# A change to a kernel

A Trainium2 kernel in raw Bass. Each change is traced through the code before it is run; then its result is given, and at the end why.

## The inputs

From the reference program:

~~~python
kernel_name = 'mk_recurrent_d2_jaxref_r8_2ba5a2'
~~~

The reference program's inputs, by name, type and shape:

~~~text
L0_attn_x: float32 [2, 1024, 128]
L0_attn_Wq: float32 [128, 128]
L0_attn_bq: float32 [128]
L0_attn_Wk: float32 [128, 128]
L0_attn_bk: float32 [128]
L0_attn_Wv: float32 [128, 128]
L0_attn_bv: float32 [128]
L0_attn_Wp: float32 [128, 128]
L0_attn_bp: float32 [128]
L0_attn_bias_table: float32 [249, 16]
L0_attn_temperature: float32 [1]
L0_ffn_router_w: float32 [8, 128]
L0_ffn_expert_bias: float32 [8]
L0_ffn_w1: float32 [8, 256, 128]
L0_ffn_w3: float32 [8, 256, 128]
L0_ffn_w2: float32 [8, 128, 256]
L0_ffn_sw1: float32 [2, 256, 128]
L0_ffn_sw3: float32 [2, 256, 128]
L0_ffn_sw2: float32 [2, 128, 256]
L1_attn_W_Q: float32 [128, 128]
L1_attn_W_K: float32 [128, 128]
L1_attn_W_V: float32 [128, 128]
L1_attn_W_O: float32 [128, 128]
L1_ffn_ln1_w: float32 [128]
L1_ffn_ln1_b: float32 [128]
L1_ffn_ln2_w: float32 [128]
L1_ffn_ln2_b: float32 [128]
L1_ffn_smha_sim: float32 [128, 8]
L1_ffn_smha_gates: float32 [8]
L1_ffn_q_proj: float32 [8, 128, 128]
L1_ffn_k_proj: float32 [8, 128, 128]
L1_ffn_v_proj: float32 [8, 128, 128]
L1_ffn_o_proj: float32 [8, 128, 128]
L1_ffn_moe_sim: float32 [128, 8]
L1_ffn_moe_gates: float32 [8]
L1_ffn_w1: float32 [8, 128, 128]
L1_ffn_w2: float32 [8, 128, 128]
~~~

## The kernel

This version passes the check below. Parts that the changes do not touch are left out, as marked.

~~~python
import math
from contextlib import ExitStack
import concourse.bass as bass
from concourse import mybir
F32 = mybir.dt.float32
BF16 = mybir.dt.bfloat16
F32R = mybir.dt.float32r
ALU = mybir.AluOpType
ACT = mybir.ActivationFunctionType
AX = mybir.AxisListType
P = 128
C = 128
BATCH, SEQ = 2, 1024
TOK = BATCH * SEQ
NT = TOK // P
NC = TOK // 512
# ... lines 17 to 19 left out
GROUPS = BATCH * NG
KT = SEQ // P
PARTS = 3
PAIRS = HG // 2
HALVES = 2 * GROUPS
# ... lines 25 to 29 left out
EXP = 8
# ... lines 31 to 73 left out
        for n, what in enumerate(s_units(layer, H)):
# ... lines 75 to 85 left out
def s_plan(layer):
    stream, ends = s_stream(layer)
    marks = [min(stands_before(layer, H, ends), len(stream)) if H + 1 < HALVES else len(stream) for H in range(HALVES)]
    plan = []
    for H in range(HALVES):
        part = stream[marks[H]:marks[H + 1] if H + 1 < HALVES else len(stream)]
# ... lines 92 to 94 left out
        for what in part:
# ... lines 96 to 98 left out
            here[i].append(what)
            done += cost(what)
        if layer == 1 and H == COMB_HALF:
            here[2].append(("C",))
        plan.append(here)
    return stream[:marks[0]], plan
def ring_of(layer):
    first, plan = s_plan(layer)
    place, n = {}, 0
    for what in first + [w for H in plan for step in H for w in step]:
        if what[0] != "K":
            place[what] = n
# ... lines 111 to 120 stand in the diff
        if n == plan["hs"]:
            order.extend([("hs", 2 * b), ("hs", 2 * b + 1)])
        if n == plan["z"]:
            order.extend([("z", 2 * b), ("z", 2 * b + 1)])
# ... lines 125 to 136 stand in the diff
    ctx = ExitStack()
    with ctx:
        def sb(name, shape, dt=F32):
            return ctx.enter_context(nc.sbuf_tensor(name, shape, dt))
        def sem(name):
            return ctx.enter_context(nc.semaphore(name))
        def dram(name, shape, dt):
            return nc.dram_tensor(name, shape, dt).ap()
        q_dram = [dram(f"q_dram{l}", (GROUPS * HG, ROWS, SEQ), BF16) for l in range(2)]
        k_dram = [dram(f"k_dram{l}", (GROUPS * HG, TROWS, SEQ), BF16) for l in range(2)]
        sum_dram = [dram(f"sum_dram{l}", (HALVES, HG, 512), F32) for l in range(2)]
# ... lines 148 to 150 left out
        def bank(n, lo=0, hi=512):
            return PS[:, n * 512 + lo:n * 512 + hi]
        xT = sb("xT", [P, TOK])
        xnT = sb("xnT", [P, TOK])
        n1T = sb("n1T", [P, TOK])
        ident = sb("ident", [P, P])
# ... lines 157 to 174 left out
        small = sb("small", [P, 10, NT])
# ... lines 176 to 184 left out
        with ExitStack() as over:
# ... lines 186 to 194 left out
            w12_hi = part("w12_hi", 8)
# ... lines 196 to 200 left out
        fw = sb("fw", [P, 6 * 1024])
# ... lines 202 to 210 left out
        V = at(64, 8).rearrange("p (g k c) -> p g k c", g=GROUPS, k=KT)
        sT1 = at(64, 8)
        Vst = at(72, 8).rearrange("p (s k j c) -> p s k j c", s=2, k=KT, j=HG)
# ... lines 214 to 217 left out
        xtok = at(32, 8).rearrange("p (t c) -> p t c", t=NT)
        ztok = at(40, 8).rearrange("p (t c) -> p t c", t=NT)
        zz = at(132, 8).rearrange("p (t c) -> p t c", t=NT)
        lrow = at(140, 2)
        q32, k32 = at(80, 8), at(88, 8)
        qsp = bf(100, 12).rearrange("p (a t) -> p a t", a=PARTS)
# ... lines 224 to 232 stand in the diff
                    tmp[:, 512 + 64 * b:512 + 64 * b + 64].rearrange("p (e t) -> p e t", e=EXP)]
            return [tmp[:, k * 128:(k + 1) * 128].rearrange("p (t e) -> p t e", e=EXP) for k in range(4)] + [
                tmp[:, 512:640].rearrange("p (e t) -> p e t", e=EXP)]
        stats = gate_tmp[:, 640:736].rearrange("p (t n) -> p t n", t=NT)
        tblr = at(124, 5)[0:HEADS, 0:REL]
        dfull = at(124, 5)[0:HEADS, 256:256 + DREV]
        dpart = at(124, 5)[0:HEADS, 640:1216].bitcast(BF16).rearrange("h (a n) -> h a n", a=PARTS)
        cwb = at(100, 16).rearrange("p (s t) -> p s t", s=2)
        fw0 = fw[:, 0:1536].rearrange("p (s n) -> p s n", s=2)
        fa = fw[:, 2048:3072].rearrange("p (s n) -> p s n", s=2)
        fg = fw[:, 3072:5120].rearrange("p (s n) -> p s n", s=4)
        x_r = [x_hi, x_lo]
        g_r = [g_hi_lo[:, 2048 * h:2048 * (h + 1)].rearrange("p (s n) -> p s n", s=4) for h in range(2)]
# ... lines 246 to 252 stand in the diff
        Xe = [at(72, 4), at(76, 4)]
        Xe_r = [e_hi_lo[:, h * TOK:(h + 1) * TOK].rearrange("p (s t) -> p s t", s=2) for h in range(2)]
        P1 = [at(108, 4), at(128, 4)]
        vtok = [at(96, 4).rearrange("p (k c) -> p k c", k=KT), at(140, 4).rearrange("p (k c) -> p k c", k=KT)]
        qT, kT, vT = [at(100, 4), fw[:, 0:1024]], [at(104, 4), fw[:, 1024:2048]], [at(108, 4), fw[:, 2048:3072]]
        attnT = at(112, 8)
        hsT = at(120, 8)
        PT = [at(132, 8).rearrange("p (k q) -> p k q", k=KT // 2), at(80, 16).rearrange("p (k q) -> p k q", k=KT)]
        Xo = at(72, 8).rearrange("p (s t) -> p s t", s=4)
# ... lines 262 to 268 stand in the diff
        gg = at(72, 8).rearrange("p (s t) -> p s t", s=4)
        otok = at(72, 8).rearrange("p (t c) -> p t c", t=NT)
        bq, bk, bp = cols[:, 0:1], cols[:, 1:2], cols[:, 2:3]
        ln_w = [cols[:, 3:4], cols[:, 5:6]]
        ln_b = [cols[:, 4:5], cols[:, 6:7]]
        temp, qscale = cols[:, 7:8], cols[:, 8:9]
        x_in = [sem(f"x_in{c}") for c in range(NC)]
# ... lines 276 to 278 left out
        var_ready, rstd_ready = sem("var_ready"), sem("rstd_ready")
# ... lines 280 to 285 left out
        qk_stored = [[sem(f"qk_stored{l}{b}") for b in range(BATCH)] for l in range(2)]
# ... lines 287 to 303 left out
        rw_in = [sem(f"rw_in{e}") for e in range(EXP)]
        x_made, x_used, x_ev, vt_ps, vt_ev = (sem(n) for n in ("x_made", "x_used", "x_ev", "vt_ps", "vt_ev"))
        s1_ps, s1_max, s1_exp, s1_p, turn_full, o1_ps, o1_ev = (sem(n) for n in (
            "s1_ps", "s1_max", "s1_exp", "s1_p", "turn_full", "o1_ps", "o1_ev"))
        turn_free = [sem(f"turn_free{n}") for n in range(2)]
        ew_split, ehi_made, elo_made, n2hi_made, n2lo_made, mw_hi, mw_split = (sem(n) for n in (
            "ew_split", "ehi_made", "elo_made", "n2hi_made", "n2lo_made", "mw_hi", "mw_split"))
        ox_made, ox_used, hs_ev = sem("ox_made"), sem("ox_used"), sem("hs_ev")
# ... lines 312 to 330 left out
        def turn_bank(what, lo=0, hi=512):
            return bank(4 + TURN[what] % 2, lo, hi)
        def wait_turn(eng, what):
            eng.wait_ge(turn_full, TURN[what] + 1)
# ... lines 335 to 338 left out
        def chunk(n):
            return slice(512 * n, 512 * (n + 1))
        def ffn_experts(eng, expert, chain=None, per=0):
# ... lines 342 to 354 left out
        def _(sp):
# ... lines 356 to 381 left out
            def store_qk(l, b):
# ... lines 383 to 390 left out
                for row, parts in K_ROWS:
                    for n in range(parts):
                        dst = bass.AP(tensor=k_dram[l].tensor, offset=(b * HEADS * TROWS + (row + n) * HD) * SEQ,
                                      ap=[[TROWS * SEQ, HEADS], [SEQ, HD], [1, SEQ]])
                        sp.dma_start(dst, ksp[:, n, b * SEQ:(b + 1) * SEQ]).then_inc(qk_stored[l][b], 16)
# ... lines 396 to 488 left out
            sp.wait_ge(drev_stored, 16 * PARTS * BATCH)
# ... lines 490 to 505 left out
            def proj_weights(n, name):
                if n == 0:
                    sp.wait_ge(att[0]["r_done"], HALVES)
                    sp.wait_ge(y_ev, NC)
                sp.dma_start(fw[:, n * 1024:(n + 1) * 1024].rearrange("p (e c) -> p e c", e=EXP),
                             a["L1_ffn_" + name].rearrange("e c h -> c e h")).then_inc(fw_in, 16)
            rows = [comb_dram[n].rearrange("(e t) k -> e (t k)", e=EXP) for n in (1, 2)]
            def load_rw(n, *experts):
                for e in experts:
                    sp.dma_start(rwb[e], rows[n][e].partition_broadcast(P)).then_inc(rw_in[e], 16)
            def comb_out():
                sp.wait_ge(att[1]["ring_free"], place[1]["C",] + 1)
# ... lines 518 to 528 left out
            sp.wait_ge(att[1]["st_ps"], HG * steps_before(1, HALVES))
            load_rw(0, 6, 7)
            sp.wait_ge(fw_in, 16 * 4)
            sp.wait_ge(att[1]["r_done"], HALVES)
            proj_weights(4, "w1")
            proj_weights(5, "w2")
            for b in range(BATCH):
                wait_read(sp, ("comb", b))
# ... lines 537 to 539 left out
                sp.wait_ge(ox_made, 16 * (b + 1))
                rows_b = comb_dram[2].rearrange("(b e t) k -> b e (t k)", b=BATCH, e=EXP)[b]
                for e in range(EXP):
                    sp.dma_start(rwb[e][:, b * SEQ:(b + 1) * SEQ], rows_b[e].partition_broadcast(P)).then_inc(rw_in[e], 16)
# ... lines 544 to 547 left out
            sp.wait_ge(stored, 16 * NC)
        @block.gpsimd
        def _(pool):
# ... lines 551 to 578 left out
            def attention(l):
# ... lines 580 to 586 left out
                def max_parts(H):
# ... lines 588 to 600 left out
                    g.tensor_tensor(part[2], rest, part[1], ALU.subtract).then_inc(A["mp_ready"], 1)
                def normalise(H):
                    G, h = H // 2, H % 2
                    pool.wait_ge(A["rb_in"], 16 * (H + 1))
                    g.tensor_tensor(OT[:, G, 512 * h:512 * (h + 1)], Osb[:, h, :], RB[l][:, h, :], ALU.mult).then_inc(A["r_done"], 1)
# ... lines 606 to 618 left out
            def weights_split(n, half):
# ... lines 620 to 625 left out
                for k in (0, 256):
                    own.link(g.tensor_copy(hi[:, k:k + 256], w[:, k:k + 256]))
                    g.tensor_tensor(lo[:, k:k + 256], w[:, k:k + 256], hi[:, k:k + 256], ALU.subtract).then_inc(ew_split, 1)
# ... lines 629 to 633 left out
            for c in range(NC):
                part = slice(512 * c, 512 * (c + 1))
                pool.wait_ge(xhi_made, c + 1)
                g.tensor_tensor(x_r[1][:, part], xnT[:, part], x_r[0][:, part], ALU.subtract).then_inc(xlo_made, 1)
            def gate_units(n, n_term, base, slot, kind):
# ... lines 639 to 641 left out
                for u in range(8):
                    pool.wait_ge(g_made, n_term + base + u + 1)
                    g_ = fg[:, u % 4, :]
                    g.tensor_tensor(g_, g_, cwb[:, slot, 512 * (u // 2):512 * (u // 2 + 1)], ALU.mult).then_inc(gw_made, 1)
# ... lines 646 to 650 left out
            g.tensor_tensor(w_e_lo[4], w, w_e_hi[4], ALU.subtract).then_inc(mw_split, 1)
            for c in range(NC):
                pool.wait_ge(n2hi_made, c + 1)
                g.tensor_tensor(n2_r[1][:, chunk(c)], xnT[:, chunk(c)], n2_r[0][:, chunk(c)], ALU.subtract).then_inc(n2lo_made, 1)
        @block.scalar
        def _(act):
            s = nc.scalar
            def copies(first, dst, count_from):
                for c in range(NC):
                    act.wait_ge(tr_ps, count_from + c + 1)
                    s.activation(dst(c), bank(first + c), ACT.Copy).then_inc(tr_ev, 1)
            def split_hi(l, b):
                part = slice(b * SEQ, (b + 1) * SEQ)
                for n, (src, dst) in enumerate(((q32, qsp), (k32, ksp))):
                    act.wait_ge(q_ev if n == 0 else k_ev, 4 * l + 2 * b + 2)
                    s.activation(dst[:, 0, part], src[:, part], ACT.Copy).then_inc(hi_done, 1)
                for n, (src, dst) in enumerate(((q32, qsp), (k32, ksp))):
                    act.wait_ge(rest_done, 4 * l + 2 * b + n + 1)
                    s.activation(dst[:, 1, part], src[:, part], ACT.Copy).then_inc(mid_done, 1)
            def rows_out(n, b_rows):
                act.wait_ge(rows_ps, n + 1)
                s.activation(lrow, bank(b_rows), ACT.Copy).then_inc(rows_ev, 1)
# ... lines 673 to 676 left out
            def attention(l):
                A = att[l]
                def evac(H):
# ... lines 680 to 682 left out
                    s.activation(Osb[:, H % 2, :], bank(7), ACT.Copy).then_inc(A["o_ev"], 1)
# ... lines 684 to 699 left out
            def root_var(n):
                act.wait_ge(var_ready, n)
                s.activation(small[:, 2, :], small[:, 1, :], ACT.Sqrt).then_inc(rstd_ready, 1)
            def root_squares(n):
                act.wait_ge(ss_ready, n)
                s.activation(gl[:, n, 128:152], gl[:, n, 128:152], ACT.Sqrt).then_inc(norm_ready, 1)
# ... lines 706 to 717 left out
            s.activation(w_r[:, 0, 0, 0:512], fw0[:, 0, 0:512], ACT.Copy).then_inc(whi_made, 1)
            for c in range(NC):
                part = slice(512 * c, 512 * (c + 1))
                s.activation(x_r[0][:, part], xnT[:, part], ACT.Copy).then_inc(xhi_made, 1)
            gate_exps(1)
            act.wait_ge(late_in, 16 * LATE_LOADS)
            s.activation(gl[:, 0, 0:2 * EXP], erow[:, 1:3, :].rearrange("p a e -> p (a e)"), ACT.Exp, scale=-1.0).then_inc(gate_exp, 1)
            def silu_units(n, n_term, base, slot, kind):
                start = n_term + base
                for u in range(8):
# ... lines 728 to 731 left out
                    if u == 4 and not (isinstance(n, int) and n == FFN_SEQ - 1):
                        act.wait_ge(f_w[1 - slot], (start + 8 - (8 if slot == 0 else 0)) + 16)
                        s.activation(w_r[:, 1 - slot, 0, 0:512], fw0[:, 1 - slot, 0:512], ACT.Copy).then_inc(whi_made, 1)
            act.wait_ge(cb_ev, 1)
            for b in range(BATCH):
# ... lines 737 to 739 left out
            for c in range(NC):
                s.activation(n1T[:, 512 * c:512 * (c + 1)], bank(4 + c), ACT.Silu).then_inc(y_ev, 1)
# ... lines 742 to 745 left out
            for b in range(BATCH):
                for c in (2 * b, 2 * b + 1):
                    act.wait_ge(k_ps, 4 + c + 1)
                    s.activation(k32[:, 512 * c:512 * (c + 1)], bank(4 + c), ACT.Copy).then_inc(k_ev, 1)
                split_hi(1, b)
            root_var(3)
            for c in range(NC):
                act.wait_ge(tr_ps, 16 + c + 1)
                s.activation(n1T[:, 512 * c:512 * (c + 1)], bank(4 + c), ACT.Identity, bias=ln_b[0], scale=ln_w[0]).then_inc(tr_ev, 1)
            act.wait_ge(tr_ev, 20)
            s.activation(zz.rearrange("p t c -> p (t c)"), n1T[:, :], ACT.Square).then_inc(sq_ready, 1)
            rows_out(1, 4)
            root_squares(1)
            attention(1)
            def projected(c):
                act.wait_ge(att[1]["pj_ps"], c + 1)
# ... lines 762 to 795 stand in the diff
                        s.activation(xnT[:, chunk(c)], turn_bank(("z", c)), ACT.Identity, bias=ln_b[1], scale=ln_w[1])\
                            .then_inc(read_sem(("z", c)), 1)
# ... lines 798 to 803 stand in the diff
                if n == plan["rows"]:
                    wait_turn(act, ("rows", b))
                    s.activation(lrow2[b], turn_bank(("rows", b)), ACT.Copy).then_inc(read_sem(("rows", b)), 1)
# ... lines 807 to 815 stand in the diff
                    if i >= 2:
                        wait_turn(act, ("P", i - 2, int((i - 2) % KT >= 4)))
                    w = (qt + 1) * P
                    s.activation(P1[i % 2][:, 0:w], PS[:, 1024 * (i % 2):1024 * (i % 2) + w], ACT.Exp,
                                 bias=small[:, 4, i:i + 1], accum_out=small[:, 5, i:i + 1]).then_inc(s1_exp, 1)
                if 2 <= i < TILES + 2:
                    q, qt = i - 2, (i - 2) % KT
                    b, half = q // KT, qt // 4
                    if b == 1:
                        act.wait_ge(o1_ps, half + 1)
                    for part in range(1 + half):
                        k0, k1 = 4 * part, min(qt + 1, 4 * part + 4)
                        what = ("P", q, part)
# ... lines 829 to 850 stand in the diff
            for c in range(NC):
                act.wait_ge(fin_ps, c + 1)
                s.activation(otok[:, 4 * c:4 * c + 4, :].rearrange("p t c -> p (t c)"), bank(c), ACT.Copy).then_inc(fin_ev, 1)
        @block.vector
        def _(dve):
            own = Chain(dve, dve_own)
            v = nc.vector
            mean, var, rs, dd = small[:, 0, :], small[:, 1, :], small[:, 2, :], small[:, 3, :]
            def layer_norm(n, src, dst, ready=None):
                for t in range(NT):
                    if ready and t % 4 == 0:
                        ready(t // 4)
                    ins = v.bn_stats(stats[:, t, :], src[:, t, :])
                own.link(ins)
                own.link(v.tensor_tensor(dd, stats[:, :, 1], stats[:, :, 4], ALU.add))
                own.link(v.tensor_scalar(mean, dd, 0.5, None, ALU.mult))
                own.link(v.tensor_tensor(dd, stats[:, :, 1], stats[:, :, 4], ALU.subtract))
                own.link(v.scalar_tensor_tensor(dd, dd, 0.25, dd, ALU.mult, ALU.mult))
                own.link(v.tensor_tensor(var, stats[:, :, 2], stats[:, :, 5], ALU.add))
                own.link(v.scalar_tensor_tensor(var, var, 1.0 / C, dd, ALU.mult, ALU.add))
                v.tensor_scalar(var, var, LN_EPS, None, ALU.add).then_inc(var_ready, 1)
                dve.wait_ge(rstd_ready, n)
                own.link(v.reciprocal(rs, rs))
                for t in range(NT):
                    ins = v.tensor_scalar(dst[:, t, :], src[:, t, :], mean[:, t:t + 1], rs[:, t:t + 1], ALU.subtract, ALU.mult)
                    if t % 4 == 3:
                        ins.then_inc(z_ready, 1)
            def split_rest(l, b):
                part = slice(b * SEQ, (b + 1) * SEQ)
                for n, (src, dst) in enumerate(((q32, qsp), (k32, ksp))):
                    dve.wait_ge(hi_done, 4 * l + 2 * b + n + 1)
                    v.tensor_tensor(src[:, part], src[:, part], dst[:, 0, part], ALU.subtract).then_inc(rest_done, 1)
                for n, (src, dst) in enumerate(((q32, qsp), (k32, ksp))):
                    dve.wait_ge(mid_done, 4 * l + 2 * b + n + 1)
                    v.tensor_tensor(dst[:, 2, part], src[:, part], dst[:, 1, part], ALU.subtract).then_inc(split_done, 1)
# ... lines 886 to 909 left out
            def gate_shift(n):
# ... lines 911 to 921 left out
                v.tensor_tensor(gated[:, :, :], src[:, :, :], per_token(small[:, 7, tokens(n)], n), ALU.subtract).then_inc(gx_ready, 1)
            def gate_weights(n):
                _, top2, _, gated, comb = gate_bufs(n)
# ... lines 925 to 930 left out
                v.tensor_tensor(comb[:, :, :].rearrange("p e t -> p t e"), gated[:, :, :], per_token(small[:, 9, tokens(n)], n),
                                ALU.mult).then_inc(comb_ready, 1)
# ... lines 933 to 935 left out
            def gate(n):
# ... lines 937 to 948 left out
            def gate_logits(n):
# ... lines 950 to 954 left out
                own.link(v.tensor_tensor(lg[:, :, :], raw, per_token(gl[:, n, 128:144], n), ALU.mult))
                own.link(v.tensor_tensor(lg[:, :, :], lg[:, :, :], per_expert(gl[:, n, 144:152], n), ALU.mult))
                own.link(v.tensor_tensor(lg[:, :, :], lg[:, :, :], per_expert(erow[:, n, :], n), ALU.subtract))
            def second_raw(b):
                part, what = gl[:, 2 - 2 * b, :], ("logits", b)
                wait_turn(dve, what)
                src = turn_bank(what).rearrange("p (k c e) -> p c k e", k=4, c=NC)[:, 2 * b:2 * b + 2]
# ... lines 962 to 964 left out
                v.tensor_copy(part[:, 72:80], turn_bank(what, free, free + EXP)).then_inc(read_sem(what), 1)
            def second_logits(b):
# ... lines 967 to 972 left out
                own.link(v.tensor_tensor(lg[:, :, :], raw, per_token(part[:, 64:72], n), ALU.mult))
                own.link(v.tensor_tensor(lg[:, :, :], lg[:, :, :], per_expert(part[:, 72:80], n), ALU.mult))
                own.link(v.tensor_tensor(lg[:, :, :], lg[:, :, :], per_expert(erow[:, 2, :], n), ALU.subtract))
            def second_comb(b):
                what = ("comb", b)
                wait_turn(dve, what)
                v.tensor_copy(combT[:, :], turn_bank(what, 0, P)).then_inc(read_sem(what), 1)
            def second_stats(b):
                part = slice(KT * b, KT * (b + 1))
                m_, v_, d_ = small[:, 0, part], small[:, 1, part], small[:, 3, part]
# ... lines 983 to 991 stand in the diff
                own.link(v.scalar_tensor_tensor(d_, d_, 0.25, d_, ALU.mult, ALU.mult))
                own.link(v.tensor_tensor(v_, st[:, :, 2], st[:, :, 5], ALU.add))
                own.link(v.scalar_tensor_tensor(v_, v_, 1.0 / C, d_, ALU.mult, ALU.add))
                v.tensor_scalar(v_, v_, LN_EPS, None, ALU.add).then_inc(var_ready, 1)
            def second_norm(b):
                part = slice(KT * b, KT * (b + 1))
                dve.wait_ge(rstd_ready, 4 + b)
                own.link(v.reciprocal(small[:, 2, part], small[:, 2, part]))
                for t in range(KT):
                    n = KT * b + t
                    ins = v.tensor_scalar(ztok2[b][:, t, :], xtok2[b][:, t, :], small[:, 0, n:n + 1], small[:, 2, n:n + 1], ALU.subtract, ALU.mult)
# ... lines 1003 to 1015 stand in the diff
                    gate_shift(2 + b)
                if n == plan["comb"]:
                    gate_weights(2 + b)
                    second_comb(b)
            def attention(l):
# ... lines 1021 to 1086 left out
            for b in range(BATCH):
                for c in (2 * b, 2 * b + 1):
                    dve.wait_ge(q_ps, c + 1)
                    v.tensor_scalar(q32[:, 512 * c:512 * (c + 1)], bank(4 + c), bq, qscale, ALU.add, ALU.mult).then_inc(q_ev, 1)
                split_rest(0, b)
            values(0, 4)
            def weights_lo(n, slot):
                dve.wait_ge(whi_made, n + 1)
                v.tensor_tensor(w_r[:, slot, 1, 0:512], fw0[:, slot, 0:512], w_r[:, slot, 0, 0:512], ALU.subtract).then_inc(wlo_made, 1)
# ... lines 1096 to 1103 left out
            v.tensor_tensor(dpart[:, 2, :], dfull[:, :], dpart[:, 1, :], ALU.subtract).then_inc(drev_ready, 1)
# ... lines 1105 to 1113 left out
            v.tensor_tensor(simsq[:, :, :], router[:, 1:3, 0:EXP], router[:, 1:3, 0:EXP], ALU.mult).then_inc(gneg, 1)
            def ffn_units(n, n_term, base, slot, kind):
                start = n_term + base
                for u in range(8):
# ... lines 1118 to 1120 left out
                    v.tensor_tensor(fg[:, u % 4, :], bank(2 * (u % 2) + 1), fa[:, u % 2, :], ALU.mult).then_inc(g_made, 1)
                    if u == 4 and not (isinstance(n, int) and n == FFN_SEQ - 1):
                        weights_lo(n + 1, 1 - slot)
            dve.wait_ge(drev_stored, 16 * PARTS * BATCH)
            ffn_experts(dve, ffn_units)
            attention(0)
            for c in range(NC):
                dve.wait_ge(att[0]["pj_ps"], c + 1)
                part = slice(512 * c, 512 * (c + 1))
                dve.wait_ge(y_ev, c + 1)
                own.link(v.scalar_tensor_tensor(n1T[:, part], bank(c), bp, n1T[:, part], ALU.add, ALU.mult))
                v.tensor_tensor(xT[:, part], xT[:, part], n1T[:, part], ALU.add).then_inc(att[0]["pj_ev"], 1)
            layer_norm(2, xtok, ztok, lambda c: dve.wait_ge(tr_ev, 8 + c + 1))
            for b in range(BATCH):
                for c in (2 * b, 2 * b + 1):
                    dve.wait_ge(q_ps, 4 + c + 1)
                    v.tensor_scalar(q32[:, 512 * c:512 * (c + 1)], bank(c), 1.0 / math.sqrt(HD), None, ALU.mult).then_inc(q_ev, 1)
                split_rest(1, b)
            values(1, 0)
            dve.wait_ge(z_ready, 8)
            layer_norm(3, ztok, zz)
            gate_raw(1)
            invert_sums = attention(1)
            def values_back(b):
                for c in range(2):
# ... lines 1146 to 1173 stand in the diff
                    w = (i % KT + 1) * P
                    dve.wait_ge(s1_ps, i + 1)
                    v.reduce_max(small[:, 4, i:i + 1], PS[:, 1024 * (i % 2):1024 * (i % 2) + w], axis=AX.X, negate=True).then_inc(s1_max, 1)
                if i == 1:
                    values_back(1)
                if 1 <= i <= TILES:
                    q = i - 1
                    w = (q % KT + 1) * P
# ... lines 1182 to 1208 stand in the diff
            for c in range(NC):
                part = slice(512 * c, 512 * (c + 1))
                dve.wait_ge(fin_silu, c + 1)
                own.link(v.tensor_tensor(hsT[:, part], hsT[:, part], sT1[:, part], ALU.mult))
                v.tensor_tensor(hsT[:, part], hsT[:, part], xT[:, part], ALU.add).then_inc(fin_x, 1)
        @block.tensor
        def _(pe):
            def mm(out_, lhsT, rhs, start=True, stop=True):
                return nc.tensor.matmul(out_, lhsT, rhs, start=start, stop=stop)
            def split_mm(out_, w, x, start=True, stop=True):
                mm(out_, w[0], x[0], start=start, stop=False)
                mm(out_, w[0], x[1], start=False, stop=False)
                return mm(out_, w[1], x[0], start=False, stop=stop)
            def transposes(src, first, ready):
                for c in range(NC):
                    ready(c)
                    for k in range(4):
                        ins = nc.tensor.transpose(bank(first + c, P * k, P * (k + 1)), src(4 * c + k), ident[:, :])
                    ins.then_inc(tr_ps, 1)
            def project_qk(l, q_first, k_first, ready):
                for b in range(BATCH):
                    for w, first, done in ((wq, q_first, q_ps), (wk, k_first, k_ps)):
                        for c in (2 * b, 2 * b + 1):
                            ready(c)
                            mm(bank(first + c), w[:, l, :], xnT[:, 512 * c:512 * (c + 1)]).then_inc(done, 1)
            def project_v(l, first, ready):
                for c in range(NC):
# ... lines 1236 to 1240 left out
            def comb_T(n, b_):
                pe.wait_ge(comb_ready, n + 1)
                nc.tensor.transpose(bank(b_, 0, P), gate_bufs(n)[4][:, :, :].rearrange("p e t -> p (e t)"), ident[:, :]).then_inc(cb_ps, 1)
# ... lines 1244 to 1261 left out
            def attention(l):
# ... lines 1263 to 1284 left out
                def ring_unit(what):
# ... lines 1286 to 1302 left out
                    elif what[0] == "M":
                        mm(bank(U % RING, 0, P)[0:48, :], mparts[:, what[1] % 2, :], identb[:, :]).then_inc(A["ring_full"], 1)
                    else:
                        nc.tensor.transpose(bank(U % RING, 0, P), gate_bufs(1)[4][:, :, :].rearrange("p e t -> p (e t)"),
                                            ident[:, :]).then_inc(A["ring_full"], 1)
# ... lines 1308 to 1347 left out
                if l == 0:
                    pe.wait_ge(y_ev, NC)
# ... lines 1350 to 1436 left out
            for b in range(BATCH):
                for e in range(EXP):
                    if b == 0 and e in (PROJECT, PROJECT + 1):
                        for c in (2 * (e - PROJECT), 2 * (e - PROJECT) + 1):
                            if c == 0:
                                pe.wait_ge(att[1]["o_ev"], HALVES)
# ... lines 1443 to 1445 left out
                    if b == 1 and e == 0:
                        pe.wait_ge(x_ev, 4)
                        pe.wait_ge(vt_ev, 2)
                    pe.wait_ge(elo_made, b * EXP + e + 1)
# ... lines 1450 to 1453 left out
                    ins.then_inc(x_used, 1)
                    if b == 1 and e == 0:
                        pe.wait_ge(att[1]["pj_ev"], NC)
# ... lines 1457 to 1472 left out
            def p_transposes(q):
                qt = q % KT
                pe.wait_ge(s1_p, q + 1)
                for part in range(1 + (qt >= 4)):
# ... lines 1477 to 1481 left out
                    ins.then_inc(turn_full, 1)
            def attended(n):
# ... lines 1484 to 1486 left out
                if half:
                    wait_read(pe, ("P", KT * b + 7, 0))
                if n == 0:
                    pe.wait_ge(vt_ev, 8)
                else:
                    pe.wait_ge(o1_ev, n)
# ... lines 1493 to 1495 left out
                ins.then_inc(o1_ps, 1)
            def second_chain(b, plan, n):
                if n == plan["hs"]:
                    for c in (2 * b, 2 * b + 1):
                        pe.wait_ge(hs_ev, c + 1)
                        take_turn(("hs", c))
                        for k in range(4):
                            t = 4 * c + k
                            ins = nc.tensor.transpose(turn_bank(("hs", c), P * k, P * (k + 1)), hsT[:, t * P:(t + 1) * P], ident[:, :])
                        ins.then_inc(turn_full, 1)
                if n == plan["z"]:
                    for c in (2 * b, 2 * b + 1):
                        pe.wait_ge(z_ready, 12 + c + 1)
                        take_turn(("z", c))
                        for k in range(4):
                            ins = nc.tensor.transpose(turn_bank(("z", c), P * k, P * (k + 1)), ztok2[b][:, 4 * (c % 2) + k, :], ident[:, :])
                        ins.then_inc(turn_full, 1)
                if n == plan["rows"]:
                    what = ("rows", b)
                    pe.wait_ge(sq_ready, 2 + b)
                    take_turn(what)
                    b0 = 4 + TURN[what] % 2
                    for c in (2 * b, 2 * b + 1):
                        dst = PS[32 * c:32 * (c + 1), 512 * b0:512 * (b0 + 1)]
                        mm(dst, router[:, 2, :], xnT[:, chunk(c)], stop=False)
                        ins = mm(dst, sum_col[:, :], zz2[b][:, chunk(c % 2)], start=False)
                    ins.then_inc(turn_full, 1)
                if n == plan["logits"]:
                    what = ("logits", b)
                    wait_read(pe, ("rows", b))
                    take_turn(what)
                    for k in range(4):
                        nc.tensor.transpose(turn_bank(what, P * k, P * (k + 1)), lrow2[b][:, P * k:P * (k + 1)], ident[:, :])
                    free = 64 * (1 - b)
                    mm(turn_bank(what, free, free + EXP), ones[:, :], simsq[:, 1, :]).then_inc(turn_full, 1)
                if n == plan["comb"]:
# ... lines 1532 to 1538 stand in the diff
                if i < TILES:
                    scores(i)
                if i == 0:
# ... lines 1542 to 1558 stand in the diff
            for b in range(BATCH):
                pe.wait_ge(n2lo_made, 2 * (b + 1))
                for u in range(2 * EXP + MOE_LAG):
                    if u < 2 * EXP:
                        U, e, c = 16 * b + u, u // 2, u % 2
                        if U >= 4:
# ... lines 1565 to 1570 stand in the diff
                        pe.wait_ge(i_g, D + 1)
# ... lines 1572 to 1579 stand in the diff
                    t = 4 * c + k
                    ins = nc.tensor.transpose(bank(c, P * k, P * (k + 1)), hsT[:, t * P:(t + 1) * P], ident[:, :])
                ins.then_inc(fin_ps, 1)
_NAMES = ["L0_attn_x", "L0_attn_Wq", "L0_attn_bq", "L0_attn_Wk", "L0_attn_bk", "L0_attn_Wv", "L0_attn_bv", "L0_attn_Wp",
          "L0_attn_bp", "L0_attn_temperature", "L0_ffn_expert_bias", "L1_ffn_ln1_w", "L1_ffn_ln1_b", "L1_ffn_ln2_w",
          "L1_ffn_ln2_b", "L1_ffn_smha_sim", "L1_ffn_smha_gates", "L1_ffn_q_proj", "L1_ffn_k_proj", "L1_ffn_v_proj",
# ... lines 1586 to 1612 left out
~~~

## The check

Each version is built for the chip and then run in the instruction-level simulator with its race detector on. The run must end, and the outputs must be finite and agree with the reference within bounds. A version can fail by a data race, a semaphore race, a deadlock, NaN or inf, wrong values, a read of memory that it has not written, or a refusal by the build. The simulator fills memory that was never written with NaN and refuses most reads of bytes that still belong to an earlier tile.

## Change 1, to the kernel above

~~~diff
--- before.py
+++ after.py
@@ -111,10 +111,15 @@
             n += 1
     return place, n
 TILES = BATCH * KT
-STEPS = TILES + 8
-VALUES_AT, PROJECT_AT = 6, 8
-CHAIN_0 = {"hs": 17, "z": 19, "rows": 20, "logits": 21, "comb": 23}
-CHAIN_1 = {"hs": 0, "z": 4, "rows": 6, "logits": 8, "comb": 12}
+VALUES_AT = 6
+MULTIPLY = {}
+for _n, (_first, _per) in enumerate(((7, 2), (11, 4), (15, 2), (19, 4))):
+    for _e in range(EXP):
+        MULTIPLY.setdefault(_first + _e // _per, []).append((_n, _e))
+SUMS_AT = {12: 0, 14: 1, 20: 2, 22: 3}
+STEPS = 23
+CHAIN_0 = {"hs": 14, "stats": 15, "sqrt": 15, "norm": 16, "z": 17, "split": 19, "rows": 18, "logits": 19, "gate": 20, "comb": 21}
+CHAIN_1 = {"hs": 22, "stats": 23, "sqrt": 23, "norm": 23, "z": 26, "split": 29, "rows": 28, "logits": 30, "gate": 31, "comb": 33}
 def turn_places():
     order = []
     def chain(b, plan, n):
@@ -125,12 +130,11 @@
         for name in ("rows", "logits", "comb"):
             if n == plan[name]:
                 order.append((name, b))
-    for i in range(STEPS):
+    for i in range(STEPS + 2 * EXP):
         if 2 <= i < TILES + 2:
             order.extend([("P", i - 2, part) for part in range(1 + ((i - 2) % KT >= 4))])
         chain(0, CHAIN_0, i)
-    for u in range(2 * EXP + 3):
-        chain(1, CHAIN_1, u)
+        chain(1, CHAIN_1, i)
     return {what: n for n, what in enumerate(order)}
 TURN = turn_places()
 def block_net(nc, a, out):
@@ -224,9 +228,11 @@
         ksp = bf(112, 12).rearrange("p (a t) -> p a t", a=PARTS)
         gate_tmp = at(129, 3)
         gate1_tmp = fw[:, 5 * 1024:6 * 1024]
+        gate2_tmp = n1T[:, 0:768]
+        stats2 = n1T[:, 768:768 + 6 * NT].rearrange("p (t n) -> p t n", t=NT)
         RB = [fw[:, n * 1024:(n + 1) * 1024].rearrange("p (s q) -> p s q", s=2) for n in (0, 4)]
         def gate_bufs(n):
-            tmp = gate1_tmp if n == 1 else gate_tmp
+            tmp = gate1_tmp if n == 1 else gate2_tmp if n >= 2 else gate_tmp
             if n >= 2:
                 b = n - 2
                 return [tmp[:, k * 128 + 64 * b:k * 128 + 64 * b + 64].rearrange("p (t e) -> p t e", e=EXP) for k in range(4)] + [
@@ -246,7 +252,7 @@
         w_r = w_hi_lo[:, :].rearrange("p (s h n) -> p s h n", s=2, h=2)
         fwo = fw[:, 3 * 1024:4 * 1024].rearrange("p (e c) -> p e c", e=EXP)
         w_e_hi = [w_hi_lo[:, n * 1024:(n + 1) * 1024].rearrange("p (e c) -> p e c", e=EXP) for n in range(3)]
-        w_e_hi += [None] + [w12_hi[:, n * 1024:(n + 1) * 1024].rearrange("p (e c) -> p e c", e=EXP) for n in range(2)]
+        w_e_hi += [None, w12_hi[:, 0:1024].rearrange("p (e c) -> p e c", e=EXP)]
         w_e_lo = [fw_lo[:, n * 1024:(n + 1) * 1024].rearrange("p (e c) -> p e c", e=EXP) for n in range(6)]
         rw_at = (0, 8, 16, 32, 48, 56, 24, 40)
         rwb = [at(k, 8) for k in rw_at]
@@ -262,7 +268,7 @@
         xtok2 = [at(96, 4).rearrange("p (t c) -> p t c", t=KT), at(140, 4).rearrange("p (t c) -> p t c", t=KT)]
         ztok2 = [at(100, 4).rearrange("p (t c) -> p t c", t=KT), fw[:, 0:1024].rearrange("p (t c) -> p t c", t=KT)]
         zz2 = [fw[:, 2048:3072], fw[:, 1024:2048]]
-        lrow2 = [fw[:, 1024:1536], fw[:, 2048:2560]]
+        lrow2 = [n1T[:, 1024:1536], n1T[:, 1536:2048]]
         fw2 = fw[:, 5 * 1024:6 * 1024].rearrange("p (e c) -> p e c", e=EXP)
         n2_r = [e_hi_lo[:, h * TOK:(h + 1) * TOK] for h in range(2)]
         ga = at(112, 8).rearrange("p (s t) -> p s t", s=4)
@@ -762,34 +768,38 @@
                 if c == 0:
                     act.wait_ge(att[1]["v_staged"], GROUPS)
                 s.activation(sT1[:, 512 * c:512 * (c + 1)], bank(6 + c % 2), ACT.Copy).then_inc(att[1]["pj_ev"], 1)
+            def second_qv(b):
+                act.wait_ge(x_used, b * EXP + EXP)
+                for c in range(2):
+                    s.activation(qT[b][:, chunk(c)], bank(c), ACT.Copy, scale=1.0 / math.sqrt(C)).then_inc(x_ev, 1)
+                for c in range(2):
+                    s.activation(vT[b][:, chunk(c)], bank(4 + c), ACT.Copy).then_inc(x_ev, 1)
             for b in range(BATCH):
                 for e in range(EXP):
                     act.wait_ge(x_made, b * EXP + e + 1)
-                    if e >= 2:
+                    if b or e >= 2:
                         act.wait_ge(x_used, b * EXP + e - 1)
                     s.activation(Xe_r[0][:, e % 2, :], Xe[e % 2], ACT.Copy).then_inc(ehi_made, 1)
                     if b == 0 and e in (PROJECT, PROJECT + 1):
                         for c in (2 * (e - PROJECT), 2 * (e - PROJECT) + 1):
                             projected(c)
-                act.wait_ge(x_used, b * EXP + EXP)
-                for c in range(2):
-                    s.activation(qT[b][:, chunk(c)], bank(c), ACT.Copy, scale=1.0 / math.sqrt(C)).then_inc(x_ev, 1)
-                for c in range(2):
-                    s.activation(vT[b][:, chunk(c)], bank(4 + c), ACT.Copy).then_inc(x_ev, 1)
+                    if b == 1 and e == 0:
+                        second_qv(0)
+            second_qv(1)
             def chain(b, plan, n):
                 if n == plan["hs"]:
                     for c in (2 * b, 2 * b + 1):
                         wait_turn(act, ("hs", c))
                         dst = xtok2[b][:, 4 * (c % 2):4 * (c % 2) + 4, :].rearrange("p t c -> p (t c)")
                         s.activation(dst, turn_bank(("hs", c)), ACT.Copy).then_inc(read_sem(("hs", c)), 1)
-                if n == plan["hs"] + 1:
-                    act.wait_ge(var_ready, 4 + b)
-                    part = slice(KT * b, KT * (b + 1))
-                    s.activation(small[:, 2, part], small[:, 1, part], ACT.Sqrt).then_inc(rstd_ready, 1)
                     if b == 0:
                         act.wait_ge(fw_in, 16 * 6)
                         w = fw[:, 4 * 1024:5 * 1024].rearrange("p (e c) -> p e c", e=EXP)
                         s.activation(w_e_hi[4], w, ACT.Copy).then_inc(mw_hi, 1)
+                if n == plan["sqrt"]:
+                    act.wait_ge(var_ready, 4 + b)
+                    part = slice(KT * b, KT * (b + 1))
+                    s.activation(small[:, 2, part], small[:, 1, part], ACT.Sqrt).then_inc(rstd_ready, 1)
                 if n == plan["z"]:
                     for c in (2 * b, 2 * b + 1):
                         wait_turn(act, ("z", c))
@@ -798,6 +808,7 @@
                     for c in (2 * b, 2 * b + 1):
                         wait_read(act, ("z", c))
                     s.activation(zz2[b], xnT[:, b * SEQ:(b + 1) * SEQ], ACT.Square).then_inc(sq_ready, 1)
+                if n == plan["split"]:
                     act.wait_ge(o1_ps, 4)
                     for c in (2 * b, 2 * b + 1):
                         s.activation(n2_r[0][:, chunk(c)], xnT[:, chunk(c)], ACT.Copy).then_inc(n2hi_made, 1)
@@ -807,9 +818,13 @@
                 if n == plan["logits"]:
                     wait_read(act, ("logits", b))
                     s.activation(gl[:, 2 - 2 * b, 64:80], gl[:, 2 - 2 * b, 64:80], ACT.Sqrt).then_inc(norm_ready, 1)
-                if n == plan["logits"] + 1:
+                if n == plan["gate"]:
                     gate_exps(3 + b)
             for i in range(STEPS):
+                if (i - VALUES_AT - 1) % 4 == 0 and 0 <= (i - VALUES_AT - 1) // 4 < NC:
+                    n = (i - VALUES_AT - 1) // 4
+                    act.wait_ge(o1_ps, n + 1)
+                    s.activation(attnT[:, chunk(n)], bank(6), ACT.Copy).then_inc(o1_ev, 1)
                 if i < TILES:
                     b, qt = i // KT, i % KT
                     act.wait_ge(s1_max, i + 1)
@@ -829,22 +844,19 @@
                         wait_turn(act, what)
                         s.activation(PT[half][:, k0:k1, (qt % 4) * P:(qt % 4 + 1) * P],
                                      turn_bank(what, 0, (k1 - k0) * P).rearrange("p (k q) -> p k q", q=P), ACT.Copy).then_inc(read_sem(what), 1)
-                if i >= VALUES_AT + 1 and (i - VALUES_AT - 1) % 4 == 0 and (i - VALUES_AT - 1) // 4 < NC:
-                    n = (i - VALUES_AT - 1) // 4
-                    act.wait_ge(o1_ps, n + 1)
-                    s.activation(attnT[:, chunk(n)], bank(6), ACT.Copy).then_inc(o1_ev, 1)
                 chain(0, CHAIN_0, i)
+                chain(1, CHAIN_1, i)
             for b in range(BATCH):
                 for u in range(2 * EXP):
                     U = 16 * b + u
+                    if b == 0:
+                        chain(1, CHAIN_1, STEPS + u)
                     act.wait_ge(i_ps, U + 1)
                     if U < 4:
                         act.wait_ge(ox_made, 4 * EXP)
                     else:
                         act.wait_ge(i_g, U - 3)
                     s.activation(ga[:, U % 4, :], bank(U % 4), ACT.Gelu).then_inc(i_gelu, 1)
-                    if b == 0:
-                        chain(1, CHAIN_1, u)
             for c in range(NC):
                 act.wait_ge(moe_ev, c + 1)
                 s.activation(hsT[:, 512 * c:512 * (c + 1)], hsT[:, 512 * c:512 * (c + 1)], ACT.Silu).then_inc(fin_silu, 1)
@@ -983,9 +995,9 @@
                 for c in (2 * b, 2 * b + 1):
                     wait_read(dve, ("hs", c))
                 for t in range(KT):
-                    ins = v.bn_stats(stats[:, KT * b + t, :], xtok2[b][:, t, :])
+                    ins = v.bn_stats(stats2[:, KT * b + t, :], xtok2[b][:, t, :])
                 own.link(ins)
-                st = stats[:, part, :]
+                st = stats2[:, part, :]
                 own.link(v.tensor_tensor(d_, st[:, :, 1], st[:, :, 4], ALU.add))
                 own.link(v.tensor_scalar(m_, d_, 0.5, None, ALU.mult))
                 own.link(v.tensor_tensor(d_, st[:, :, 1], st[:, :, 4], ALU.subtract))
@@ -1003,13 +1015,13 @@
                     if t % 4 == 3:
                         ins.then_inc(z_ready, 1)
             def chain(b, plan, n):
-                if n == plan["hs"] + 1:
+                if n == plan["stats"]:
                     second_stats(b)
-                if n == plan["hs"] + 2:
+                if n == plan["norm"]:
                     second_norm(b)
                 if n == plan["logits"]:
                     second_raw(b)
-                if n == plan["logits"] + 1:
+                if n == plan["gate"]:
                     second_logits(b)
                     gate_first(2 + b)
                     gate_second(2 + b)
@@ -1146,28 +1158,32 @@
                     dve.wait_ge(vt_ps, b * 2 + c + 1)
                     v.tensor_copy(vtok[b][:, 4 * c:4 * c + 4, :].rearrange("p k c -> p (k c)"), bank(6 + c)).then_inc(vt_ev, 1)
             dve.wait_ge(att[1]["av_done"], steps_before(1, HALVES))
-            for b in range(BATCH):
-                tok = slice(b * SEQ, (b + 1) * SEQ)
-                for e in range(EXP + 1):
-                    if b == 0 and e == 2:
-                        invert_sums(HALVES - 1)
-                    if e < EXP:
-                        if e >= 2:
-                            dve.wait_ge(elo_made, b * EXP + e - 1)
-                        dve.wait_ge(rw_in[e], 16)
-                        v.tensor_tensor(Xe[e % 2], n1T[:, tok], rwb[e][:, tok], ALU.mult).then_inc(x_made, 1)
-                    if e >= 1:
-                        dve.wait_ge(ehi_made, b * EXP + e)
-                        v.tensor_tensor(Xe_r[1][:, (e - 1) % 2, :], Xe[(e - 1) % 2], Xe_r[0][:, (e - 1) % 2, :],
-                                        ALU.subtract).then_inc(elo_made, 1)
-                    if b == 1 and e == 2:
-                        values_back(0)
+            def second_k(b):
                 dve.wait_ge(x_used, b * EXP + EXP)
                 for c in range(2):
                     v.tensor_copy(kT[b][:, chunk(c)], bank(2 + c)).then_inc(vt_ev, 1)
-            for i in range(STEPS + 1):
-                if i >= PROJECT_AT + 4 and (i - PROJECT_AT) % 4 == 0:
-                    n = (i - PROJECT_AT) // 4 - 1
+            for x in range(BATCH * EXP + 1):
+                if x == 2:
+                    invert_sums(HALVES - 1)
+                if x < BATCH * EXP:
+                    b, e = x // EXP, x % EXP
+                    tok = slice(b * SEQ, (b + 1) * SEQ)
+                    if x >= 2:
+                        dve.wait_ge(elo_made, x - 1)
+                    dve.wait_ge(rw_in[e], 16)
+                    v.tensor_tensor(Xe[x % 2], n1T[:, tok], rwb[e][:, tok], ALU.mult).then_inc(x_made, 1)
+                if x >= 1:
+                    dve.wait_ge(ehi_made, x)
+                    v.tensor_tensor(Xe_r[1][:, (x - 1) % 2, :], Xe[(x - 1) % 2], Xe_r[0][:, (x - 1) % 2, :],
+                                    ALU.subtract).then_inc(elo_made, 1)
+                if x == EXP + 1:
+                    second_k(0)
+                if x == EXP + 2:
+                    values_back(0)
+            second_k(1)
+            for i in range(STEPS):
+                if i in SUMS_AT:
+                    n = SUMS_AT[i]
                     dve.wait_ge(ox_used, EXP * (n + 1))
                     v.tensor_tensor(hsT[:, chunk(n)], bank(7), xnT[:, chunk(n)], ALU.add).then_inc(hs_ev, 1)
                 if i < TILES:
@@ -1182,27 +1198,24 @@
                     dve.wait_ge(s1_exp, q + 1)
                     own.link(v.reciprocal(small[:, 6, q:q + 1], small[:, 5, q:q + 1]))
                     v.tensor_scalar(P1[q % 2][:, 0:w], P1[q % 2][:, 0:w], small[:, 6, q:q + 1], None, ALU.mult).then_inc(s1_p, 1)
-                if PROJECT_AT <= i < STEPS:
-                    n, k = (i - PROJECT_AT) // 4, (i - PROJECT_AT) % 4
+                for n, e in MULTIPLY.get(i, ()):
+                    x = EXP * n + e
                     dve.wait_ge(o1_ev, n + 1)
-                    for e in (2 * k, 2 * k + 1):
-                        x = EXP * n + e
-                        if x >= 4:
-                            dve.wait_ge(ox_used, x - 3)
-                        v.tensor_tensor(Xo[:, x % 4, :], attnT[:, chunk(n)], rwb[e][:, chunk(n)], ALU.mult).then_inc(ox_made, 1)
-                if i == CHAIN_0["hs"] + 1:
-                    wait_turn(dve, ("P", TILES - 1, 1))
+                    if x >= 4:
+                        dve.wait_ge(ox_used, x - 3)
+                    v.tensor_tensor(Xo[:, x % 4, :], attnT[:, chunk(n)], rwb[e][:, chunk(n)], ALU.mult).then_inc(ox_made, 1)
                 chain(0, CHAIN_0, i)
+                chain(1, CHAIN_1, i)
             for b in range(BATCH):
                 for u in range(2 * EXP):
                     U, e, c = 16 * b + u, u // 2, u % 2
+                    if b == 0:
+                        chain(1, CHAIN_1, STEPS + u)
                     dve.wait_ge(i_gelu, U + 1)
                     if U >= 4:
                         dve.wait_ge(i_used, U - 3)
                     dve.wait_ge(rw_in[e], 32 + 16 * b)
                     v.tensor_tensor(gg[:, U % 4, :], ga[:, U % 4, :], rwb[e][:, chunk(2 * b + c)], ALU.mult).then_inc(i_g, 1)
-                    if b == 0:
-                        chain(1, CHAIN_1, u)
                 dve.wait_ge(i_used, 16 * (b + 1))
                 for c in (2 * b, 2 * b + 1):
                     v.tensor_tensor(hsT[:, chunk(c)], bank(6 + c % 2), hsT[:, chunk(c)], ALU.add).then_inc(moe_ev, 1)
@@ -1532,7 +1545,7 @@
                     what = ("comb", b)
                     pe.wait_ge(comb_ready, 3 + b)
                     take_turn(what)
-                    nc.tensor.transpose(turn_bank(what, 0, P), gate_tmp[:, 512:640], ident[:, :]).then_inc(turn_full, 1)
+                    nc.tensor.transpose(turn_bank(what, 0, P), gate2_tmp[:, 512:640], ident[:, :]).then_inc(turn_full, 1)
             pe.wait_ge(x_ev, 8)
             pe.wait_ge(vt_ev, 6)
             for i in range(STEPS):
@@ -1542,17 +1555,16 @@
                     value_transposes(1)
                 if 2 <= i < TILES + 2:
                     p_transposes(i - 2)
-                if PROJECT_AT <= i:
-                    n, k = (i - PROJECT_AT) // 4, (i - PROJECT_AT) % 4
-                    if n and k == 0:
+                for n, e in MULTIPLY.get(i - 1, ()):
+                    x = EXP * n + e
+                    if n and e == 0:
                         pe.wait_ge(hs_ev, n)
-                    for e in (2 * k, 2 * k + 1):
-                        x = EXP * n + e
-                        pe.wait_ge(ox_made, x + 1)
-                        mm(bank(7), fwo[:, e, :], Xo[:, x % 4, :], start=e == 0, stop=e == EXP - 1).then_inc(ox_used, 1)
+                    pe.wait_ge(ox_made, x + 1)
+                    mm(bank(7), fwo[:, e, :], Xo[:, x % 4, :], start=e == 0, stop=e == EXP - 1).then_inc(ox_used, 1)
                 if i >= VALUES_AT and (i - VALUES_AT) % 4 == 0 and (i - VALUES_AT) // 4 < NC:
                     attended((i - VALUES_AT) // 4)
                 second_chain(0, CHAIN_0, i)
+                second_chain(1, CHAIN_1, i)
             pe.wait_ge(mw_split, 1)
             pe.wait_ge(s1_exp, TILES)
             MOE_LAG = 3
@@ -1565,6 +1577,8 @@
                             pe.wait_ge(i_gelu, U - 3)
                         split_mm(bank(U % 4), [w_e_hi[4][:, e, :], w_e_lo[4][:, e, :]],
                                  [n2_r[h][:, chunk(2 * b + c)] for h in range(2)]).then_inc(i_ps, 1)
+                    if b == 0:
+                        second_chain(1, CHAIN_1, STEPS + u)
                     if u >= MOE_LAG:
                         d = u - MOE_LAG
                         D, e, c = 16 * b + d, d // 2, d % 2
@@ -1572,8 +1586,6 @@
                         if d < 2:
                             pe.wait_ge(moe_ev, 2) if b else pe.wait_ge(o1_ev, 4)
                         mm(bank(6 + c), fw2[:, e, :], gg[:, D % 4, :], start=e == 0, stop=e == EXP - 1).then_inc(i_used, 1)
-                    if b == 0:
-                        second_chain(1, CHAIN_1, u)
             for c in range(NC):
                 pe.wait_ge(fin_x, c + 1)
                 for k in range(4):
~~~

### Trace

1. Hunks in order.
 - Tables: MULTIPLY, SUMS_AT, STEPS=23, and CHAIN_0 and CHAIN_1 with new keys; turn order now runs over i in 0..38 with both chains.
 - Buffers: gate2_tmp = n1T[0:768], stats2 = n1T[768:864], lrow2 in n1T[1024:2048]; w_e_hi loses entry 5.
 - ACT expert stage: second_qv(0) after ehi of b=1, e=0; x_used wait when `b or e >= 2`.
 - ACT chain: mw_hi moves to the hs step; sqrt, split and gate get their own steps.
 - ACT loop: the attnT copy moves to the top of the step; chain 1 goes in front of the Gelu.
 - DVE: stats2; chain steps; one x loop of 17 trips with second_k; SUMS_AT; MULTIPLY; `wait_turn(dve, ("P", TILES - 1, 1))` removed.
 - PE: gate2_tmp transposed; MULTIPLY.get(i - 1); chain 1 in the main loop and before the lagged matmul.

2. Tables by hand. DVE multiplies n=0 at 7..10 (two each), n=1 at 11,12 (four each), n=2 at 15..18, n=3 at 19,20. PE uses them one step later: 8..11, 12,13, 16..19, 20,21. attended(n) is at 6,10,14,18, and ACT copies bank 6 at 7,11,15,19. Sums are at 12,14,20,22. All 32 products and four sums fit in 0..22. At i=3 on ACT, (3-7)//4 = -1 is excluded.

3. Do turn numbers match PE's order? turn_places appends P, chain 0, chain 1; PE runs p_transposes, second_chain(0), second_chain(1), with hs, z, rows, logits, comb inside. At i=14: P(12,0), P(12,1), hs0, hs1. i=22 gives hs2, hs3; after that z is u=3, rows u=5, logits u=7, comb u=10, and PE passes STEPS + u. They match.

4. Expert stage, x=8. ACT waits x_used 7 (slot 0 last used by x=6), then posts ehi_made 9. It then runs second_qv(0), which waits x_used 8. DVE at x=9 makes Xe, waits ehi_made 9, posts elo_made 9, then second_k(0) waits x_used 8 and posts vt_ev 2. PE's b=1, e=0 waits x_ev 4, vt_ev 2 and elo_made 9. All are posted without PE's x=8, so banks 0..5 are read before being restarted and there is no cycle. ACT's ehi for x=9 waits x_used 8 and comes after second_qv(0), which needs nothing from DVE x=10. The count vt_ev stays 2, 4, 6, 8. At x=16 DVE only finishes lo for 15.

5. Could DVE overwrite Xe_r[1] too early? lo of y follows ehi_made y+1, which follows x_used y-1. Product y-2 has used the slot. Closed.

6. Main loop deadlock check on ox_used. DVE 9: x=4,5 wait 1,2, from PE 8. DVE 11: x=11 waits 8, from PE 11, whose p_transposes(9) needs s1_p 10 of DVE 10. DVE 12 first waits ox_used 8 and posts hs_ev 1; PE 12 needs that for n=1, then posts 9..12, which x=12..15 need. DVE 14 waits 16 from PE 13. DVE 19: x=27 waits 24; PE 19 consumes x=22,23 before its logits chain. DVE 20 sums n=2 after 24, posting hs_ev 3 for PE 20. DVE 22 waits 32 from PE 21, and PE 22's hs chain then finds hs_ev 4. No cycle.

7. Chain 0. PE 14 needs hs_ev 2 (DVE 14 top) and turns freed by ACT 14's P(12) copies, which wait o1_ps 2 and their own turns. DVE 15: products need o1_ev 3 from ACT 15 top; stats post var_ready 4; ACT sqrt at 15 comes after its exp(15), which DVE 15's top served. DVE 16 norm gets rstd_ready 4 and brings z_ready to 14. PE 17 z, ACT 17 square, PE 18 rows, DVE 19 raw, ACT 19 sqrt, DVE 20 gate, ACT 20 exps, DVE 21 weights, PE 21 comb. Every producer is earlier or in the same step without a return edge.

8. Overlays. xtok2[0] at 96 is vtok[0], last read by attended(1); ACT waited o1_ps 2 at i=11. ztok2[0] at 100 is qT[0], last read by scores(7); DVE has waited s1_ps 16. zz2[0] is vT[1], transposed at PE step 0, and ACT has since waited on later PE turns; the Trainium skill's TensorE page says MATMULs complete in program order. xtok2[1] at 140 is vtok[1]; ACT waited o1_ps 4 at 19 before writing at 22. ztok2[1] and zz2[1] are qT[1] and kT[1], dead after scores(15).

9. The removed DVE wait: was it needed? Old stats lay in gate_tmp at 129..132, under P1[1] at 128..132, still read by P transposes. Now stats2 and gate buffers are in n1T, whose last printed reader is the DVE multiply at x=15. ACT's lrow2 write follows x_made 16. So the wait went together with its reason. The fields 0:768, 768:864, 1024:1536 and 1536:2048 are disjoint.

10. Is anything unwritten read? The comb transpose for b=0 reads n1T[576:640] before b=1's part is made; those bytes hold old finite n1T, and only b=0 rows are needed. lrow2[0] copies all partitions of a turn bank, which hs and z transposes have filled across 512 columns.

11. mw_hi moved from step 18 to 14. w_e_hi[4] is w12_hi[0:1024]; its place is in left-out lines. MoE-time buffers leave 104..112 or 132..140 for an 8 KiB part. At 104 the first half is kT[0], dead. At 132 it is PT[0], last read by attended(2), and ACT writes only after `wait_turn(act, ("hs", c))`, whose transpose PE issues after attended(2). Either place is ordered; another cannot be ruled out on the page.

12. xnT: z of chain 0 overwrites chunks 0,1 at 17; sums 0,1 read them at 12,14. Chunks 2,3 are read by 22 and written at 26. n2_r[0] still waits o1_ps 4, at split 19.

13. MoE loop. u=0: DVE stats, ACT sqrt, DVE norm, with ACT's sqrt before its Gelu. PE u=3: z needs z_ready 16 and U=3 no Gelu; then i_g 1 from DVE u=0. u=7: PE needs i_gelu 4, DVE raw, then ACT sqrt, then Gelu 7. u=8: DVE gate shift precedes its own i_gelu 9 wait, so ACT's exps are served. u=10: DVE posts comb_ready 4 before i_gelu 11; DVE 9 needed i_used 6, from PE 8. No cycle.

14. combT is rewritten at u=10, after DVE waited rw_in[0] 32, which follows the b=0 store and reload on SP. The rwb reload for b=1 waits ox_made 32, while DVE reads chunks 0,1. Some of SP's lines between the two reloads of rw_in[e] are left out; DVE's e=5 wait now falls after its comb read.

15. First use of gg (Xo's bytes): DVE waited ox_used 32 at step 22. ga over attnT waits `ox_made, 4 * EXP`. Bank 7 restarts after hs_ev 4. Closed.

16. Weighing: no printed line shows a fault. The riskiest new access is the early w_e_hi[4] write, held by the hs turn wait, followed by gate scratch in n1T, held by x_made through DVE's ehi_made waits. The forecast is a pass, with some doubt over the unseen overlay.

Verdict before the run: it passes the check (chance of passing: 80 in 100).

### Result

The version passed the check. It also gave the right result on a Trainium2 chip.

## Why change 1 passed

A near version failed with a data race:

~~~text
RaceCondition: Single-core race (core 0)
WRITE(e_hi_lo) without proper synchronization with prior op READ(e_hi_lo) which is PE instruction #5090, but this WRITE is only synchronized with PE instructions through #5075.
Prior Instruction I-14766 :  PE Matmult out=[dt.float32@PS_set+2048:[[4096, 128], [1, 512]]] in=[dt.float32r@e_hi_lo_set:[[4096, 128], [1, 512]], dt.float32r@fw_lo_set+2816:[[6144, 128], [1, 128]]] start_tensor_calc=False stop_tensor_calc=False tile_size=(128, 128) tile_position=(0, 0) 
[cut]
~~~

From that version to this one:

~~~diff
--- before.py
+++ after.py
@@ -778,5 +778,5 @@
                 for e in range(EXP):
                     act.wait_ge(x_made, b * EXP + e + 1)
-                    if e >= 2:
+                    if b or e >= 2:
                         act.wait_ge(x_used, b * EXP + e - 1)
                     s.activation(Xe_r[0][:, e % 2, :], Xe[e % 2], ACT.Copy).then_inc(ehi_made, 1)
~~~

The weak point is the join of the two expert passes. Before the change, ACT waited `x_used` 8 in its q/v copies, and DVE waited 8 before making the first product of b=1. The change moves both waits behind that product: `second_qv(0)` follows ACT's ehi write of b=1, e=0, and `second_k(0)` runs at x=9. Only `if b or e >= 2:` still orders the write. At b=1, e=0 it waits `x_used` 7, so product 6, the last user of slot 0, is finished. The lo half inherits this order through `ehi_made` 9.

The near version has `if e >= 2:`, which skips the wait at b=1, e=0. Its last direct `x_used` wait is 6, which covers products 0 to 5. The message's read fits product 6: `e_hi_lo` at offset 0 is slot 0 of the hi half. `fw_lo` at 2816 is 2048 + 6 * 128, so weight 2, e=6. PS+2048 is bank 4. The writer is cut off; it is likely ACT's `Xe_r[0][:, e % 2, :]` copy.

The deciding rule comes from the code and the message: when one engine rewrites a slot that another engine reads, the write must be synchronized with the last reader, here by a wait that covers it.

The trace in hindsight. The forecast was right. Steps 4 and 5 decided it: `x_used` 7 for x=8, with product 6 as the slot's last user, and the lo half covered through `ehi_made` 9. The near version's message confirms this place. Step 16 ranked the early `w_e_hi[4]` write as riskiest, whereas the near version broke at the expert slots. Step 11 rested on a guess about where `w12_hi` lies, and step 14 left SP's unprinted waits open. The pass settles both for the simulator. The right result on the chip shows no harm there but does not by itself prove that order.

To carry over. When two passes over a double-buffered slot are merged and the full drain between them moves behind the next pass's first write, check that the per-slot wait also runs for that pass's first trips, where a guard such as `e >= 2` skips it.
